# A change to a kernel

A Trainium2 kernel in Tile for eight cores. Each change is traced through the code before it is run; then its result is given, and at the end why.

## The inputs

From the reference program:

~~~python
kernel_name = 'mk_adaln_d2_jaxref_r8_9ef1ff'
~~~

The reference program's inputs, by name, type and shape, before any split over the cores:

~~~text
L0_attn_x: bfloat16 [2, 1024, 128]
L0_attn_Wq: bfloat16 [128, 128]
L0_attn_bq: bfloat16 [128]
L0_attn_Wl: bfloat16 [128, 32]
L0_attn_bl: bfloat16 [32]
L0_attn_Wk: bfloat16 [32, 128]
L0_attn_bk: bfloat16 [128]
L0_attn_Wv: bfloat16 [32, 128]
L0_attn_bv: bfloat16 [128]
L0_attn_Wo: bfloat16 [128, 128]
L0_attn_bo: bfloat16 [128]
L0_ffn_router_w: bfloat16 [8, 128]
L0_ffn_w1_w: bfloat16 [8, 512, 128]
L0_ffn_w1_b: bfloat16 [8, 512]
L0_ffn_w2_w: bfloat16 [8, 128, 512]
L0_ffn_w2_b: bfloat16 [8, 128]
L0_ffn_wg_w: bfloat16 [8, 512, 128]
L0_ffn_wg_b: bfloat16 [8, 512]
L0_c: bfloat16 [2, 128]
L0_wmod: bfloat16 [128, 768]
L1_attn_Wq: bfloat16 [128, 128]
L1_attn_bq: bfloat16 [128]
L1_attn_Wk: bfloat16 [128, 128]
L1_attn_bk: bfloat16 [128]
L1_attn_Wv: bfloat16 [128, 128]
L1_attn_bv: bfloat16 [128]
L1_attn_Wo: bfloat16 [128, 128]
L1_attn_bo: bfloat16 [128]
L1_ffn_shared_w1: bfloat16 [512, 128]
L1_ffn_shared_w2: bfloat16 [128, 512]
L1_ffn_experts_w1: bfloat16 [8, 512, 128]
L1_ffn_experts_w2: bfloat16 [8, 128, 512]
L1_ffn_gate_w: bfloat16 [8, 128]
L1_c: bfloat16 [2, 128]
L1_wmod: bfloat16 [128, 768]
~~~

## The kernel

This version passes the check below.

~~~python
import math
from concourse import mybir
import concourse.bass as bass
from concourse.kernels.custom_comms.mesh import tile_mesh_allgather_device
F32 = mybir.dt.float32
BF = mybir.dt.bfloat16
ACT = mybir.ActivationFunctionType
ALU = mybir.AluOpType
AX = mybir.AxisListType
GROUPS = [list(range(8))]
H = 16
SCALE = 8 ** -0.5
LIMIT = 60.0
NA = 4
I32 = mybir.dt.int32
def input_shard_spec():
    return {
        "L0_attn_x": ("core_a", None, None),
        "L0_c": ("core_a", None),
        "L1_c": ("core_a", None),
    }
def kernel(tc, ins, outs):
    nc = tc.nc
    V, S, P, T = nc.vector, nc.scalar, nc.gpsimd, nc.tensor
    out = outs[0]
    with tc.sbuf_pool(name="sb", bufs=1) as sb, \
            tc.sbuf_pool(name="wk", bufs=2) as wk, \
            tc.psum_pool(name="psc", bufs=2) as psc, \
            tc.psum_pool(name="psb", bufs=2) as psb, \
            tc.psum_pool(name="psm", bufs=2) as psm:
        EN = mybir.EngineType
        zz = sb.tile([128, 512], BF, name="zz")
        idb = sb.tile([128, 128], BF, name="idb")
        idf = sb.tile([128, 128], F32, name="idf")
        hm = sb.tile([128, H], F32, name="hm")
        hmb16 = sb.tile([128, H], BF, name="hmb16")
        ones = sb.tile([1, 512], BF, name="ones")
        epst = sb.tile([128, 1], F32, name="epst")
        vx = sb.tile([128, 8, H, 9], BF, name="vx")
        P.memset(epst[:], 1e-5)
        mh = sb.tile([128, 1], F32, name="mh")
        P.memset(mh[:], -0.5)
        tiny = sb.tile([128, 1], F32, name="tiny")
        P.memset(tiny[:], 1e-30)
        ee = sb.tile([128, 1], F32, name="ee")
        P.memset(ee[:], math.e)
        P.memset(idb[:], 0.0)
        P.affine_select(out=idb[:], in_=idb[:], pattern=[[-1, 128]], compare_op=ALU.not_equal,
                        fill=1.0, base=0, channel_multiplier=1)
        P.memset(hm[:], 1.0)
        P.affine_select(out=hm[:], in_=hm[:], pattern=[[-8, H]], compare_op=ALU.is_ge,
                        fill=0.0, base=0, channel_multiplier=1)
        P.affine_select(out=hm[:], in_=hm[:], pattern=[[8, H]], compare_op=ALU.is_ge,
                        fill=0.0, base=7, channel_multiplier=-1)
        hms = sb.tile([128, H], F32, name="hms")
        P.tensor_scalar(hms[:], hm[:], SCALE, None, ALU.mult)
        def load(name, shape, eng, view=None, dst=None):
            t = dst
            if t is None:
                t = sb.tile(shape, BF, name="w_" + name)
                t = t[:]
            src = ins[name]
            if view == "col":
                src = src[:].unsqueeze(1)
            elif view == "cT":
                src = src[0:1, :].rearrange("o d -> d o")
            elif len(src.shape) == 1:
                src = src[:].unsqueeze(0)
            else:
                src = src[:, :]
            eng.dma_start(out=t, in_=src)
            return t
        SQ, AQ, PQ = nc.sync, nc.scalar, nc.gpsimd
        xk = sb.tile([128, 8, 128], BF, name="xk")
        xsrc = ins["L0_attn_x"][0].rearrange("(p t) d -> p t d", p=128)
        SQ.dma_start(out=xk[:], in_=xsrc)
        cT = [load("L0_c", [128, 1], AQ, "cT"), None]
        wmod = [load("L0_wmod", [128, 768], AQ), None]
        tc.keep_in_program_order(S.preload_act_table_set("natural_log_exp_and_others"))
        Wl0 = load("L0_attn_Wl", [128, 32], SQ)
        Wkv0 = sb.tile([32, 2, 128], BF, name="Wkv0")
        load("L0_attn_Wk", None, SQ, dst=Wkv0[:, 0, :])
        load("L0_attn_Wv", None, SQ, dst=Wkv0[:, 1, :])
        Wq0 = load("L0_attn_Wq", [128, 128], SQ)
        bq0 = load("L0_attn_bq", [128, 1], SQ, "col")
        bl0 = load("L0_attn_bl", [32, 1], SQ, "col")
        bv0 = load("L0_attn_bv", [128, 1], SQ, "col")
        Wo0 = load("L0_attn_Wo", [128, 128], SQ)
        bo0 = load("L0_attn_bo", [1, 128], SQ)
        rw0 = load("L0_ffn_router_w", [8, 128], SQ)
        cT[1] = load("L1_c", [128, 1], SQ, "cT")
        wmod[1] = load("L1_wmod", [128, 768], SQ)
        P.memset(vx[:, :, :, 8:9], 1.0)
        P.memset(idf[:], 0.0)
        P.affine_select(out=idf[:], in_=idf[:], pattern=[[-1, 128]], compare_op=ALU.not_equal,
                        fill=1.0, base=0, channel_multiplier=1)
        wgT = sb.tile([128, 1, 4096], BF, name="wgT")
        w1T = sb.tile([128, 1, 4096], BF, name="w1T")
        w2T = sb.tile([128, 4, 1024], BF, name="w2T")
        v1T = sb.tile([128, 1, 4608], BF, name="v1T")
        v2T = sb.tile([128, 4, 1152], BF, name="v2T")
        tr = SQ.dma_start_transpose
        tr(out=wgT[:], in_=ins["L0_ffn_wg_w"][:, :, :].rearrange("e f d -> (e f) d"))
        tr(out=w1T[:], in_=ins["L0_ffn_w1_w"][:, :, :].rearrange("e f d -> (e f) d"))
        tr(out=w2T[:], in_=ins["L0_ffn_w2_w"][:, :, :].rearrange("e d f -> (e d) f"))
        tr(out=v1T[:, :, 0:512], in_=ins["L1_ffn_shared_w1"][:, :])
        tr(out=v1T[:, :, 512:4608], in_=ins["L1_ffn_experts_w1"][:, :, :].rearrange("e f d -> (e f) d"))
        tr(out=v2T[:, :, 0:128], in_=ins["L1_ffn_shared_w2"][:, :])
        tr(out=v2T[:, :, 128:1152], in_=ins["L1_ffn_experts_w2"][:, :, :].rearrange("e d f -> (e d) f"))
        mods = [None, None]
        def modulation(l):
            e = sb.tile([128, 1], F32, name=f"ce{l}")
            S.activation(e[:], cT[l], ACT.Exp, scale=-1.0)
            yield
            V.tensor_scalar(e[:], e[:], 1.0, None, ALU.add)
            yield
            V.reciprocal(e[:], e[:])
            yield
            scf = sb.tile([128, 1], F32, name=f"scf{l}")
            V.tensor_tensor(scf[:], cT[l], e[:], ALU.mult)
            yield
            sc = sb.tile([128, 2], BF, name=f"sc{l}")
            V.tensor_copy(sc[:, 0:1], scf[:])
            yield
            V.tensor_tensor(sc[:, 1:2], scf[:], sc[:, 0:1], ALU.subtract)
            yield
            pm = psm.tile([128, 4, 2], F32, name="pm", tag="m")
            for i, ch in enumerate((0, 1, 3, 4)):
                T.matmul(pm[:, i, :], wmod[l][:, ch * 128:(ch + 1) * 128], sc[:], start=True, stop=True)
            yield
            mcol = sb.tile([128, 4], F32, name=f"mcol{l}")
            V.reduce_sum(mcol[:], pm[:], axis=AX.X)
            yield
            V.tensor_scalar(mcol[:].rearrange("p (a b) -> p a b", b=2)[:, :, 1], mcol[:].rearrange("p (a b) -> p a b", b=2)[:, :, 1],
                            1.0, None, ALU.add)
            mods[l] = (mcol, sc)
            yield
        def gates(l):
            mcol, sc = mods[l]
            scb = sb.tile([128, 2, 128], BF, name=f"scb{l}")
            V.tensor_copy(scb[:], sc[:].unsqueeze(2).to_broadcast([128, 2, 128]))
            yield
            pg = psm.tile([128, 2, 128], F32, name="pg", tag="m")
            for i, ch in enumerate((2, 5)):
                for j in range(2):
                    T.matmul(pg[:, i, :], scb[:, j, :], wmod[l][:, ch * 128:(ch + 1) * 128],
                             start=(j == 0), stop=(j == 1))
            gr = sb.tile([128, 2, 128], F32, name=f"gr{l}")
            V.tensor_copy(gr[:], pg[:])
            sg = sb.tile([128, 2, 128], F32, name=f"sg{l}")
            V.tensor_scalar(sg[:], gr[:], 0.0, 2.0, ALU.is_ge, ALU.mult)
            mg = sb.tile([128, 2, 128], F32, name=f"mg{l}")
            V.scalar_tensor_tensor(mg[:], gr[:], -1.0, gr[:], ALU.mult, ALU.max)
            V.tensor_scalar(mg[:], mg[:], 0.25, None, ALU.max)
            gab = sb.tile([128, 2, 128], F32, name=f"gab{l}")
            V.scalar_tensor_tensor(gab[:], sg[:], -1.0, mg[:], ALU.add, ALU.mult)
            mods[l] = (mcol, gab)
        st = sb.tile([128, 8, 6], F32, name="st0")
        mv = sb.tile([128, 8, 2], F32, name="mv0")
        r0 = sb.tile([128, 8], F32, name="r0")
        xnT = sb.tile([128, 8, 128], BF, name="xnT")
        kts = [sb.tile([128, 512], BF, name=f"kT{i}") for i in range(2)]
        xf = xnT[:].rearrange("p a b -> p (a b)")
        def warm(n):
            for _ in range(n):
                w = psc.tile([128, 512], F32, name="warm", tag="sc")
                T.matmul(w[:], zz[:, 0:128], zz[:], start=True, stop=True)
        nb = sb.tile([128, 8], F32, name="nb0")
        def stats(h):
            for i in range(h * 4, h * 4 + 4):
                V.bn_stats(st[:, i, :], xk[:, i, :])
                yield
            for i in range(h * 4, h * 4 + 4):
                V.bn_aggr(mv[:, i, :], st[:, i, :])
            sl = slice(h * 4, h * 4 + 4)
            S.activation(r0[:, sl], mv[:, sl, 1], ACT.Ln, bias=epst[:])
            S.activation(r0[:, sl], r0[:, sl], ACT.Exp, scale=-0.5)
            yield
        def normed(i, eng):
            xn = wk.tile([128, 128], BF, name="xn", bufs=8)
            if eng is S:
                S.activation(xn[:], xk[:, i, :], ACT.Identity, scale=r0[:, i:i + 1], bias=nb[:, i:i + 1])
            else:
                eng.tensor_scalar(xn[:], xk[:, i, :], mv[:, i, 0:1], r0[:, i:i + 1], ALU.subtract, ALU.mult)
            return xn
        region = tc.manual_schedule(engines={EN.PE, EN.DVE, EN.Activation})
        with region:
            V.memset(zz[:], 0.0)
            warm(6)
            pidp = nc.tensor.partition_id()
            own = nc.tensor.snap((pidp % 4) * 128)
            pidv = nc.vector.partition_id()
            V.memset(ones[:], 1.0)
            V.tensor_copy(hmb16[:], hm[:])
            warm(2)
            m0 = modulation(0)
            s0 = stats(0)
            for _ in range(5):
                next(m0)
                next(s0)
            next(m0)
            next(m0)
            pwl = psm.tile([32, 128], BF, name="pwl", tag="m")
            T.transpose(pwl[:], Wl0, idb[:])
            warm(2)
            wlT = sb.tile([32, 128], BF, name="wlT")
            wkv = sb.tile([128, 2, 128], BF, name="wkv")
            wq = sb.tile([128, 128], BF, name="wq")
            s1 = stats(1)
            next(s1)
            next(s1)
            next(s1)
            V.scalar_tensor_tensor(nb[:, 0:4], mv[:, 0:4, 0], -1.0, r0[:, 0:4], ALU.mult, ALU.mult)
            xns = [normed(0, P), normed(1, V), normed(2, S), normed(3, S)]
            V.tensor_copy(wlT[:], pwl[:])
            next(s1)
            next(s1)
            next(m0)
            next(m0)
            pkv = psm.tile([128, 256], F32, name="pkvw", tag="m")
            T.matmul(pkv[:], wlT[:], Wkv0[:].rearrange("p a b -> p (a b)"), start=True, stop=True)
            px0 = psb.tile([128, 4, 128], BF, name="px", tag="ptx")
            for t in range(4):
                T.transpose(px0[:, t, :], xns[t][:], idb[:])
            mcol0 = mods[0][0]
            V.tensor_scalar(wkv[:].rearrange("p a b -> p (a b)"), pkv[:], mcol0[:, 1:2], None, ALU.mult)
            S.copy(xnT[:, 0:4, :], px0[:])
            V.scalar_tensor_tensor(nb[:, 4:8], mv[:, 4:8, 0], -1.0, r0[:, 4:8], ALU.mult, ALU.mult)
            V.tensor_scalar(wq[:], Wq0, mcol0[:, 1:2], None, ALU.mult)
            sab = sb.tile([128, 1], BF, name="sab")
            V.tensor_copy(sab[:], mcol0[:, 0:1])
            xns = [normed(4, V), normed(5, V), normed(6, V), normed(7, S)]
            pcq = psm.tile([128, 1], F32, name="pcq", tag="m")
            T.matmul(pcq[:], Wq0, sab[:], start=True, stop=True)
            cq = sb.tile([128, 1], F32, name="cq")
            V.tensor_tensor(cq[:], pcq[:], bq0, ALU.add)
            pk0 = psc.tile([128, 512], F32, name="pk", tag="sc")
            T.matmul(pk0[:], wkv[:, 0, :], xf[:, 0:512], start=True, stop=True)
            S.copy(kts[0][:], pk0[:])
            qT = sb.tile([128, 2, 128], BF, name="qT")
            def project_q(s):
                p = psm.tile([128, 128], F32, name="pq", tag="m")
                T.matmul(p[:], wq[:], xf[:, bass.ds(own + s * 512, 128)], start=True, stop=True)
                return p
            pq0 = project_q(0)
            pvs = [psb.tile([128, 4, H, 8], F32, name="pvv", tag="ptx")]
            for i in range(4):
                T.matmul(pvs[0][:, i].rearrange("p h d -> p (h d)"), xnT[:, i, :], wkv[:, 1, :], start=True, stop=True)
            px1 = psb.tile([128, 4, 128], BF, name="px", tag="ptx")
            for t, xn in enumerate(xns):
                T.transpose(px1[:, t, :], xn[:], idb[:])
            S.copy(xnT[:, 4:8, :], px1[:])
            qms = {}
            def mask_q(h, s0=0, s1=2):
                t = sb.tile([128, s1 - s0, 128], BF, name=f"qm{h}_{s0}")
                V.tensor_scalar(t[:], qT[:, s0:s1, :], hm[:, h:h + 1], None, ALU.mult)
                for s in range(s0, s1):
                    qms[s, h] = t[:, s - s0, :]
            def scores(s, h, sc=None, js=range(8)):
                if sc is None:
                    sc = psc.tile([128, 8, 128], F32, name="sc", tag="sc")
                for j in js:
                    T.matmul(sc[:, j, :], kts[j // 4][:, (j % 4) * 128:(j % 4) * 128 + 128], qms[s, h],
                             start=True, stop=True)
                return sc
            for h in range(2):
                t = sb.tile([128, 128], BF, name=f"qa{h}")
                V.tensor_scalar(t[:], pq0[:], cq[:], hms[:, h:h + 1], ALU.add, ALU.mult)
                qms[0, h] = t[:]
            V.tensor_scalar(qT[:, 0, :], pq0[:], cq[:], SCALE, ALU.add, ALU.mult)
            scs = [scores(0, 0, js=range(4))]
            pk1 = psm.tile([128, 512], F32, name="pk", tag="m")
            T.matmul(pk1[:], wkv[:, 0, :], xf[:, 512:1024], start=True, stop=True)
            scs.append(scores(0, 1, js=range(4)))
            V.tensor_copy(kts[1][:], pk1[:])
            pts = [wk.tile([128, 8, 128], BF, name="pt", bufs=3) for _ in range(2)]
            for h in range(2):
                S.activation(pts[h][:, 0:4, :], scs[h][:, 0:4, :], ACT.Exp)
            mask_q(2, 0, 1)
            pq1 = project_q(1)
            pvs.append(psb.tile([128, 4, H, 8], F32, name="pvv", tag="ptx"))
            for i in range(4):
                T.matmul(pvs[1][:, i].rearrange("p h d -> p (h d)"), xnT[:, 4 + i, :], wkv[:, 1, :], start=True, stop=True)
            for h in range(2):
                scores(0, h, scs[h], range(4, 8))
                S.activation(pts[h][:, 4:8, :], scs[h][:, 4:8, :], ACT.Exp)
            scs.append(scores(0, 2, scs[0]))
            V.tensor_copy(vx[:, 0:4, :, 0:8], pvs[0][:])
            V.tensor_copy(vx[:, 4:8, :, 0:8], pvs[1][:])
            V.tensor_scalar(qT[:, 1, :], pq1[:], cq[:], SCALE, ALU.add, ALU.mult)
            for h in range(3, 5):
                mask_q(h)
            def masks():
                for h in range(5, H):
                    mask_q(h)
                    if h > 5 or h % 2:
                        yield
                for h in range(3):
                    mask_q(h, 1)
                yield
            w2b = load("L0_ffn_w2_b", [8, 128], PQ)
            Wq1 = load("L1_attn_Wq", [128, 128], PQ)
            Wk1 = load("L1_attn_Wk", [128, 128], PQ)
            Wv1 = load("L1_attn_Wv", [128, 128], PQ)
            Wo1 = load("L1_attn_Wo", [128, 128], PQ)
            bq1 = load("L1_attn_bq", [1, 128], PQ)
            bk1 = load("L1_attn_bk", [1, 128], PQ)
            bv1 = load("L1_attn_bv", [1, 128], PQ)
            bo1 = load("L1_attn_bo", [1, 128], PQ)
            rw1 = load("L1_ffn_gate_w", [8, 128], PQ)
            bgr = sb.tile([128, 128], BF, name="bgr")
            P.memset(bgr[:], 0.0)
            PQ.dma_start(out=bgr[0:32, :], in_=ins["L0_ffn_wg_b"][:, :].rearrange("e (c f) -> (e c) f", f=128))
            b1r = sb.tile([128, 128], BF, name="b1r")
            P.memset(b1r[:], 0.0)
            PQ.dma_start(out=b1r[0:32, :], in_=ins["L0_ffn_w1_b"][:, :].rearrange("e (c f) -> (e c) f", f=128))
            x1 = [sb.tile([128, 128], F32, name=f"x1{i}") for i in range(2)]
            h2f = [sb.tile([128, 128], F32, name=f"h2f{i}") for i in range(2)]
            h2a = sb.tile([128, 128], BF, name="h2a")
            h2b = sb.tile([128, 2, 128], BF, name="h2b")
            gate0 = [sb.tile([128, 8], F32, name=f"gate0{i}") for i in range(2)]
            oTs = [sb.tile([128, 128], BF, name=f"oT{i}") for i in range(2)]
            on = sb.tile([128, 2, H, 8], BF, name="on")
            flag = sb.tile([1, 1], I32, name="flag")
            late = {}
            def mod_T(x, mcol, ca, hf, s, early=False):
                st = wk.tile([128, 6], F32, name="mst")
                mv = wk.tile([128, 2], F32, name="mmv")
                V.bn_stats(st[:], x)
                V.bn_aggr(mv[:], st[:])
                r = wk.tile([128, 1], F32, name="mr")
                V.tensor_scalar(r[:], mv[:, 1:2], 1e-5, None, ALU.add)
                P.tensor_tensor(r[:], r[:], mh[:], ALU.pow)
                yield
                xn = wk.tile([128, 128], F32, name="mxn")
                V.tensor_scalar(xn[:], x, mv[:, 0:1], r[:], ALU.subtract, ALU.mult)
                yield
                p = psm.tile([128, 128], F32, name="pmt", tag="m")
                T.transpose(p[:], xn[:], idf[:])
                if not early:
                    yield
                    S.activation(h2b[:, s, :], p[:], ACT.Identity, scale=mcol[:, ca + 1:ca + 2], bias=mcol[:, ca:ca + 1])
                V.tensor_scalar(hf, p[:], mcol[:, ca + 1:ca + 2], mcol[:, ca:ca + 1], ALU.mult, ALU.add)
                if early:
                    P.tensor_copy(h2a[:], hf)
                    P.tensor_copy(h2b[:, s, :], hf)
                yield
            def route(hf, rTt, gate, renorm, early=False):
                p = psm.tile([128, 8], F32, name="pr", tag="m")
                T.matmul(p[:], hf, rTt[:], start=True, stop=True)
                lg = wk.tile([128, 8], F32, name="lg")
                V.tensor_copy(lg[:], p[:])
                m8 = wk.tile([128, 8], F32, name="m8")
                V.max(m8[:], lg[:])
                ex = wk.tile([128, 8], F32, name="ex")
                sm = wk.tile([128, 1], F32, name="sm")
                V.tensor_scalar(ex[:], lg[:], m8[:, 0:1], None, ALU.subtract)
                if early:
                    yield
                    S.activation(ex[:], ex[:], ACT.Exp)
                elif renorm:
                    th = wk.tile([128, 8], F32, name="th")
                    S.activation(th[:], ex[:], ACT.Tanh, scale=0.5)
                    V.tensor_scalar(ex[:], th[:], -1.0, 1.0, ALU.mult, ALU.add)
                    V.reciprocal(ex[:], ex[:])
                    V.scalar_tensor_tensor(ex[:], th[:], 1.0, ex[:], ALU.add, ALU.mult)
                else:
                    P.tensor_tensor(ex[:], ee[:].to_broadcast([128, 8]), ex[:], ALU.pow)
                yield
                mk = wk.tile([128, 8], F32, name="mk")
                V.scalar_tensor_tensor(mk[:], lg[:], m8[:, 1:2], ex[:], ALU.is_ge, ALU.mult)
                V.reduce_sum(sm[:], (mk if renorm else ex)[:], axis=AX.X)
                if not early:
                    yield
                V.reciprocal(sm[:], sm[:])
                if not early:
                    yield
                V.tensor_scalar(gate, mk[:], sm[:], None, ALU.mult)
            def normalise(po, s):
                rl = wk.tile([128, H], F32, name="rl")
                V.reciprocal(rl[:], po[:, :, 8])
                V.tensor_tensor(on[:, s], po[:, :, 0:8], rl[:].unsqueeze(2).to_broadcast([128, H, 8]), ALU.mult)
            def attn_out(s, early=False):
                pt2 = psm.tile([128, 128], BF, name="pot", tag="m")
                T.transpose(pt2[:], on[:, s].rearrange("p h d -> p (h d)"), idb[:])
                oT = oTs[s]
                V.tensor_copy(oT[:], pt2[:])
                yield
                pw = psm.tile([128, 128], F32, name="pw", tag="m")
                T.matmul(pw[:], oT[:], late["Wog0"][:], start=True, stop=False)
                T.matmul(pw[:], ones[:, 0:128], late["bog0"][:], start=False, stop=True)
                if not early:
                    yield
                V.tensor_tensor(x1[s][:], pw[:], xk[:, bass.ds((pidv % 4) + 4 * s, 1), :].rearrange("p o d -> p (o d)"), ALU.add)
                yield from mod_T(x1[s][:], mcol0, 2, h2f[s][:], s, early)
                yield from route(h2f[s][:], late["rT0"], gate0[s][:], False, early)
            def rT(rw, nm):
                p = psm.tile([128, 8], BF, name="prt", tag="m")
                T.transpose(p[:], rw, idb[0:8, 0:8])
                t = sb.tile([128, 8], F32, name=nm)
                V.tensor_copy(t[:], p[:])
                return t
            def scale(w2, n, l):
                gb = sb.tile([128, 128], BF, name=f"gb16{l}")
                V.tensor_copy(gb[:], mods[l][1][:, 1, :])
                yield
                for c in range(4):
                    w = w2[:, c, :].rearrange("p (e d) -> p e d", d=128)
                    V.tensor_tensor(w, w, gb[:].unsqueeze(1).to_broadcast([128, n, 128]), ALU.mult)
                    yield
            def scales():
                yield from scale(w2T, 8, 0)
                yield from scale(v2T, 9, 1)
            def side():
                yield
                [*gates(0)]
                gab = mods[0][1]
                late["Wog0"] = wg = sb.tile([128, 128], BF, name="wog0")
                V.tensor_tensor(wg[:], Wo0, gab[:, 0, :], ALU.mult)
                sq = sb.tile([128, 1280], BF, name="sq")
                P.tensor_tensor(sq[:, 0:256], qT[:].rearrange("p a b -> p (a b)"), qT[:].rearrange("p a b -> p (a b)"), ALU.mult)
                for i in range(2):
                    P.tensor_tensor(sq[:, 256 + i * 512:768 + i * 512], kts[i][:], kts[i][:], ALU.mult)
                yield
                p = psm.tile([32, 1], F32, name="plat", tag="m")
                T.matmul(p[:], Wl0, sab[:], start=True, stop=True)
                lat0 = sb.tile([32, 1], BF, name="lat0")
                V.tensor_tensor(lat0[:], p[:], bl0, ALU.add)
                yield
                yield
                p = psm.tile([128, 1], F32, name="pcv", tag="m")
                T.matmul(p[:], Wkv0[:, 1, :], lat0[:], start=True, stop=True)
                cv = sb.tile([128, 1], BF, name="cv")
                V.tensor_tensor(cv[:], p[:], bv0, ALU.add)
                yield
                p = psm.tile([1, 128], F32, name="pcb", tag="m")
                T.matmul(p[:], cv[:], Wo0, start=True, stop=True)
                br = sb.tile([1, 128], F32, name="br")
                V.tensor_tensor(br[:], p[:], bo0, ALU.add)
                late["bog0"] = bg = sb.tile([1, 128], BF, name="bog0")
                V.tensor_tensor(bg[:], br[:], gab[0:1, 0, :], ALU.mult)
                yield
                mx = sb.tile([H, 3], F32, name="mx")
                for i, (a, n) in enumerate(((0, 256), (256, 512), (768, 512))):
                    p = psm.tile([H, n], F32, name="pb", tag="m")
                    T.matmul(p[:], hmb16[:], sq[:, a:a + n], start=True, stop=True)
                    V.reduce_max(mx[:, i:i + 1], p[:], axis=AX.X)
                    yield
                V.tensor_tensor(mx[:, 1:2], mx[:, 1:2], mx[:, 2:3], ALU.max)
                V.tensor_tensor(mx[:, 0:1], mx[:, 0:1], mx[:, 1:2], ALU.mult)
                yield
                p = psm.tile([1, H], F32, name="pbt", tag="m")
                T.transpose(p[:], mx[:, 0:1], idf[0:H, 0:H])
                b1 = sb.tile([1, 1], F32, name="bnd")
                V.reduce_max(b1[:], p[:], axis=AX.X)
                V.tensor_scalar(flag[:], b1[:], LIMIT * LIMIT, None, ALU.is_lt)
                m1 = modulation(1)
                for _ in range(6):
                    next(m1)
                yield
                [*m1]
                yield
                g1 = gates(1)
                next(g1)
                yield
                [*g1]
                gab = mods[1][1]
                late["Wog1"] = wg = sb.tile([128, 128], BF, name="wog1")
                V.tensor_tensor(wg[:], Wo1, gab[:, 0, :], ALU.mult)
                late["bog1"] = bg = sb.tile([1, 128], BF, name="bog1")
                V.tensor_tensor(bg[:], bo1, gab[0:1, 0, :], ALU.mult)
                yield
                late["rT0"] = rT(rw0, "rT0")
                w2bg = sb.tile([8, 128], BF, name="w2bg")
                late["w2bg"] = w2bg
                V.tensor_tensor(w2bg[:], w2b, mods[0][1][0:8, 1, :], ALU.mult)
                yield
                late["rT1"] = rT(rw1, "rT1")
                yield
                late["bcol"] = bcol = sb.tile([128, 2, 32], F32, name="bcol")
                for i, t in enumerate((bgr, b1r)):
                    p = psm.tile([128, 32], BF, name="pbc", tag="m")
                    T.transpose(p[:], t[0:32, :], idb[0:32, 0:32])
                    V.tensor_copy(bcol[:, i, :], p[:])
                    yield
            def chain_a():
                yield
                yield
                for _ in attn_out(0, True):
                    yield
                    yield
            units = [(e, 0, 0) for e in range(NA)] + [(e, 1, 0) for e in range(NA)]
            units += [(e, 2, c) for e in range(NA, 8) for c in (0, 2)]
            gls, pls, hhs = {}, {}, {}
            def gl_bias(i):
                return units[i][1] < 2 or units[i][2] == 0
            def po_(i):
                return 512 if units[i][1] < 2 and i % 2 and i > 1 else 0
            def pl_bias(i):
                return i < NA
            def up(i, alloc=True, gl=True, pl=True):
                e, k, c = units[i]
                n = 256 if k == 2 else 128
                h2 = h2a[:] if k == 0 else h2b[:, 1, :] if k == 1 else h2b[:].rearrange("p a b -> p (a b)")
                m = 512 // n
                def mm(dst, w, b, c, m, bias):
                    if bias:
                        T.matmul(dst, b[:], idb[:, e * 4 + c:e * 4 + c + m].unsqueeze(2).to_broadcast([128, m, n]),
                                 start=True, stop=False)
                    for q in range(m):
                        f0 = e * 512 + (c + q) * 128
                        T.matmul(dst[:, q * n:q * n + n], w[:, 0, f0:f0 + 128], h2, start=not bias,
                                 stop=not bias or q == m - 1)
                if alloc and gl:
                    gls[i] = psb.tile([128, 512], F32, name="pgl", tag="ptx")
                if alloc and pl:
                    share = c or po_(i)
                    pls[i] = pls[i - 1] if share else psc.tile([128, 1024], F32, name="pl", tag="sc")
                if gl:
                    mm(gls[i][:], wgT, bgr, c, m, gl_bias(i))
                if pl and c == 0:
                    mm(pls[i][:, po_(i):po_(i) + 4 * n], w1T, b1r, 0, 4, pl_bias(i))
            groups = [(s, h) for s in range(2) for h in range(H)]
            pos = []
            extra = [masks(), side()]
            for g, (s, h) in enumerate(groups):
                if h == 0:
                    po = psb.tile([128, H, 9], F32, name="po", tag="ptx")
                    pos.append(po)
                if g < 2:
                    pt = pts[g]
                else:
                    pt = wk.tile([128, 8, 128], BF, name="pt", bufs=3)
                    S.activation(pt[:], scs[g][:], ACT.Exp)
                if g == 1:
                    scs.append(scores(*groups[3], scs[1]))
                elif 0 < g < 30:
                    scs.append(scores(*groups[g + 2]))
                elif g == 30:
                    up(0)
                for j in range(8):
                    T.matmul(po[:, h, :], pt[:, j, :], vx[:, j, h, :], start=(j == 0), stop=(j == 7))
                if h == H - 1:
                    normalise(po, s)
                    if s == 0:
                        extra.append(chain_a())
                        extra.append(scales())
                for x in list(extra):
                    next(x, None)
                if g == 22:
                    safe = nc.values_load(flag[0:1, 0:1], min_val=0, max_val=1)
        with tc.If(safe == 0):
            vxf = vx[:].rearrange("p j h d -> p j (h d)")
            onf = on[:].rearrange("p s h d -> p (s h d)")
            sc = pls[0]
            po = psm.tile([128, 9], F32, name="pof", tag="m")
            pp = psm.tile([128, 8, 128], BF, name="ppf", tag="m")
            for s in range(2):
                with tc.For_i(0, H) as h:
                    qh = wk.tile([128, 128], BF, name="qh")
                    V.tensor_scalar(qh[:], qT[:, s, :], hm[:, bass.ds(h, 1)], None, ALU.mult)
                    for j in range(2):
                        T.matmul(sc[:, j * 512:j * 512 + 512], qh[:], kts[j][:], start=True, stop=True)
                    m = wk.tile([128, 1], F32, name="fm_")
                    V.reduce_max(m[:], sc[:], axis=AX.X)
                    V.tensor_scalar(m[:], m[:], -1.0, None, ALU.mult)
                    pe = wk.tile([128, 8, 128], BF, name="pt", bufs=3)
                    S.activation(pe[:].rearrange("p a b -> p (a b)"), sc[:], ACT.Exp, bias=m[:])
                    for j in range(8):
                        T.transpose(pp[:, j, :], pe[:, j, :], idb[:])
                    pt = wk.tile([128, 8, 128], BF, name="pt", bufs=3)
                    V.tensor_copy(pt[:], pp[:])
                    for j in range(8):
                        T.matmul(po[:, 0:9], pt[:, j, :], vxf[:, j, bass.ds(h * 9, 9)], start=(j == 0), stop=(j == 7))
                    rf = wk.tile([128, 1], F32, name="rf")
                    V.reciprocal(rf[:], po[:, 8:9])
                    V.tensor_scalar(onf[:, bass.ds(h * 8 + s * 128, 8)], po[:, 0:8], rf[:], None, ALU.mult)
            for _ in attn_out(0, True):
                pass
            up(0, False)
        Wog1, bog1, rT1, bcol = late["Wog1"], late["bog1"], late["rT1"], late["bcol"]
        gT = [sb.tile([8, 128], BF, name=f"gT{i}") for i in range(2)]
        acc = [sb.tile([128, 128], F32, name=f"acc{i}") for i in range(2)]
        accp = [sb.tile([128, 128], F32, name=f"accp{i}") for i in range(2)]
        def bias2():
            for s in range(2):
                p = psm.tile([8, 128], F32, name="pgt", tag="m")
                T.transpose(p[:], gate0[s][:], idf[:])
                V.tensor_copy(gT[s][:], p[:])
                yield
            for s in range(2):
                p = psm.tile([128, 128], F32, name="pb2", tag="m")
                T.matmul(p[:], gT[s][:], late["w2bg"][:], start=True, stop=True)
                V.tensor_tensor(acc[s][:], p[:], x1[s][:], ALU.add)
                P.tensor_tensor(accp[s][:], accp[s][:], acc[s][:], ALU.add)
                yield
        peo = {}
        x2 = sb.tile([128, 2, 128], F32, name="x2")
        def down(i):
            e, k, c = units[i]
            if k == 2 and c == 0:
                return
            for s in (0, 1) if k == 2 else (k,):
                o = s * 128 if k == 2 else 0
                peo[i, s] = p = psm.tile([128, 128], F32, name="peo", tag="m")
                for q in range(4):
                    T.matmul(p[:], hhs[i][:, q, o:o + 128], w2T[:, q, e * 128:(e + 1) * 128],
                             start=(q == 0), stop=(q == 3))
        def gated(i):
            e = units[i][0]
            for s in range(2):
                if (i, s) not in peo:
                    continue
                p = peo[i, s]
                g = gate0[s][:, e:e + 1]
                if e == 7:
                    V.scalar_tensor_tensor(x2[:, s, :], p[:], g, accp[s][:], ALU.mult, ALU.add)
                elif e == 0:
                    S.activation(accp[s][:], p[:], ACT.Copy, scale=g)
                else:
                    t = wk.tile([128, 128], F32, name="dn", bufs=4)
                    S.activation(t[:], p[:], ACT.Copy, scale=g)
                    P.tensor_tensor(accp[s][:], accp[s][:], t[:], ALU.add)
        mcol1, gab1 = mods[1]
        with tc.manual_schedule(engines={EN.PE, EN.DVE, EN.Activation, EN.Pool}):
            chain_b = attn_out(1)
            bias = bias2()
            up(1, gl=False)
            next(chain_b)
            up(1, pl=False)
            next(chain_b)
            hooks = {(0, 1): [chain_b], (1, 1): [chain_b], (2, 0): [chain_b], (2, 1): [chain_b], (3, 1): [chain_b],
                     (5, 1): [chain_b] * 3, (8, 2): [bias], (9, 2): [bias], (11, 2): [bias], (12, 2): [bias]}
            def hook(i, j):
                for x in hooks.get((i, j), ()):
                    next(x, None)
            ys = {}
            def gelu(i):
                e, k, c = units[i]
                ys[i] = y = wk.tile([128, 512], BF, name="y", bufs=4)
                n = 256 if k == 2 else 128
                if gl_bias(i):
                    S.activation(y[:], gls[i][:], ACT.Gelu)
                else:
                    for q in range(2):
                        b = e * 4 + c + q
                        S.activation(y[:, q * n:q * n + n], gls[i][:, q * n:q * n + n], ACT.Gelu, bias=bcol[:, 0, b:b + 1])
            for i, (e, k, c) in enumerate(units):
                if i not in ys:
                    gelu(i)
                y, n = ys[i], 256 if k == 2 else 128
                hook(i, 0)
                hhs[i] = hhs[i - 1] if c else wk.tile([128, 4, n], BF, name=f"hh{n}", bufs=5 if k < 2 else 4)
                if pl_bias(i):
                    V.tensor_tensor(hhs[i][:].rearrange("p a b -> p (a b)"), pls[i][:, po_(i):po_(i) + 512], y[:], ALU.mult)
                else:
                    for q in range(512 // n):
                        b = e * 4 + c + q
                        V.scalar_tensor_tensor(hhs[i][:, c + q, :], pls[i][:, po_(i) + (c + q) * n:po_(i) + (c + q) * n + n],
                                               bcol[:, 1, b:b + 1], y[:, q * n:q * n + n], ALU.add, ALU.mult)
                        hook(i, 2 + q)
                if i == 2:
                    gelu(3)
                hook(i, 1)
                if i > 2:
                    gated(i - 3)
                if i > 1:
                    down(i - 2)
                if i + 2 < len(units):
                    up(i + 2)
            n = len(units)
            gated(n - 3)
            down(n - 1)
            gated(n - 1)
            hmb = hm[:].unsqueeze(2).to_broadcast([128, H, 8])
            v1 = sb.tile([128, 2, 129], BF, name="v1")
            P.memset(v1[:], 1.0)
            evr = sb.tile([128, 8, 9], F32, name="evr")
            pay = sb.tile([128, 9], F32, name="pay")
            def flat(t):
                return t[:].rearrange("p a b -> p (a b)")
            def rows(p, w, h, bias):
                T.matmul(flat(p), ones[:, 0:128], bias.unsqueeze(1).to_broadcast([1, 2, 128]), start=True, stop=False)
                yield
                for s in range(2):
                    T.matmul(p[:, s, :], h[s][:], w, start=False, stop=(s == 1))
                yield
            tc.keep_in_program_order(S.preload_act_table_set("natural_log_exp_and_others"))
            pk1 = psm.tile([128, 2, 128], F32, name="pk1", tag="m")
            pv1 = psm.tile([128, 2, 128], F32, name="pv1", tag="m")
            warm(8)
            st = sb.tile([128, 2, 6], F32, name="n3st")
            mv = sb.tile([128, 2, 2], F32, name="n3mv")
            r = sb.tile([128, 2], F32, name="n3r")
            for s in range(2):
                V.bn_stats(st[:, s, :], x2[:, s, :])
            for s in range(2):
                V.bn_aggr(mv[:, s, :], st[:, s, :])
            S.activation(r[:], mv[:, :, 1], ACT.Ln, bias=epst[:])
            S.activation(r[:], r[:], ACT.Exp, scale=-0.5)
            kk = None
            h3 = []
            for s in range(2):
                xn = sb.tile([128, 128], F32, name=f"n3xn{s}")
                V.tensor_scalar(xn[:], x2[:, s, :], mv[:, s, 0:1], r[:, s:s + 1], ALU.subtract, ALU.mult)
                p = psb.tile([128, 128], F32, name="pt3", tag="ptx")
                T.transpose(p[:], xn[:], idf[:])
                h = sb.tile([128, 128], BF, name=f"h3{s}")
                if s == 0:
                    S.activation(h[:], p[:], ACT.Identity, scale=mcol1[:, 1:2], bias=mcol1[:, 0:1])
                    kk, vv = rows(pk1, Wk1, h3, bk1), rows(pv1, Wv1, h3, bv1)
                    next(kk)
                    next(vv)
                else:
                    V.tensor_scalar(h[:], p[:], mcol1[:, 1:2], mcol1[:, 0:1], ALU.mult, ALU.add)
                h3.append(h)
            next(kk)
            next(vv)
            pq1 = psc.tile([128, 256], F32, name="pq1", tag="sc")
            T.matmul(pq1[:], bq1, ones[:, 0:256], start=True, stop=False)
            for s in range(2):
                T.matmul(pq1[:, s * 128:s * 128 + 128], Wq1, h3[s][:], start=False, stop=(s == 1))
            w = psc.tile([128, 512], F32, name="warm", tag="sc")
            for _ in range(3):
                T.matmul(w[:], zz[:, 0:128], zz[:], start=True, stop=True)
            def feat(nm, p):
                t = sb.tile([128, 256], F32, name=nm + "e")
                u = sb.tile([128, 256], F32, name=nm + "r")
                f = sb.tile([128, 256], BF, name=nm)
                S.activation(t[:], p, ACT.Exp)
                S.activation(u[:], p, ACT.Relu)
                yield f
                V.scalar_tensor_tensor(f[:], t[:], 1.0, u[:], ALU.min, ALU.add)
                yield
            fk, fq = feat("kf", flat(pk1)), feat("qf", pq1[:])
            kf = next(fk)
            V.tensor_copy(v1[:, :, 0:128], pv1[:])
            qf = next(fq)
            next(fk)
            pkv = psm.tile([128, 129], F32, name="pkv", tag="m")
            for s in range(2):
                T.matmul(pkv[:], kf[:, s * 128:s * 128 + 128], v1[:, s, :], start=(s == 0), stop=(s == 1))
            bd = sb.tile([128, H, 8], F32, name="bd")
            V.tensor_tensor(bd[:], pkv[:, 0:128].rearrange("p (h m) -> p h m", h=H), hmb, ALU.mult)
            V.tensor_copy(pay[:, 8:9], pkv[:, 128:129])
            V.reduce_sum(pay[:, 0:8], bd[:].rearrange("p h m -> p m h"), axis=AX.X)
            next(fq)
            tile_mesh_allgather_device(tc, evr[:], pay[:], "R p f -> S p R f", replica_groups=GROUPS)
            warm(6)
            kvs = sb.tile([128, 9], F32, name="kvs")
            V.reduce_sum(kvs[:], evr[:, bass.ds((pidv // 4) * 4, 4), :].rearrange("p r f -> p f r"), axis=AX.X)
            kvd = sb.tile([128, H, 8], BF, name="kvd")
            kvn = sb.tile([128, H, 8], BF, name="kvn")
            V.tensor_scalar(kvd[:], hmb, kvs[:, 8:9], None, ALU.mult)
            V.tensor_tensor(kvn[:], kvs[:, 0:8].unsqueeze(1).to_broadcast([128, H, 8]), hmb, ALU.mult)
            pden = psb.tile([128, 256], F32, name="pden", tag="ptx")
            pnum = psb.tile([128, 256], F32, name="pnum", tag="ptx")
            T.matmul(pden[:], flat(kvd), qf[:], start=True, stop=True)
            T.matmul(pnum[:], flat(kvn), qf[:], start=True, stop=True)
            dm = sb.tile([128, 256], F32, name="dm")
            S.activation(dm[:], pden[:], ACT.Ln, bias=tiny[:])
            S.activation(dm[:], dm[:], ACT.Exp, scale=-1.0)
            tc.keep_in_program_order(S.preload_act_table_set("silu_and_others"))
            pws, x3, h4f, h4b, mvs, rs = [], [], [], [], [], []
            for s in range(2):
                pw = psm.tile([128, 128], F32, name="pw1", tag="m")
                T.matmul(pw[:], ones[:, 0:128], bog1[:], start=True, stop=False)
                pws.append(pw)
            warm(3)
            for s in range(2):
                o = sb.tile([128, 128], BF, name=f"oT1{s}")
                V.scalar_tensor_tensor(o[:], dm[:, s * 128:s * 128 + 128], 1e6, pnum[:, s * 128:s * 128 + 128],
                                       ALU.min, ALU.mult)
                T.matmul(pws[s][:], o[:], Wog1[:], start=False, stop=True)
            warm(7)
            for s in range(2):
                x = sb.tile([128, 128], F32, name=f"x3{s}")
                V.tensor_tensor(x[:], pws[s][:], x2[:, s, :], ALU.add)
                st = sb.tile([128, 6], F32, name=f"n4st{s}")
                mv = sb.tile([128, 2], F32, name=f"n4mv{s}")
                r = sb.tile([128, 1], F32, name=f"n4r{s}")
                V.bn_stats(st[:], x[:])
                V.bn_aggr(mv[:], st[:])
                V.tensor_scalar(r[:], mv[:, 1:2], 1e-5, None, ALU.add)
                P.tensor_tensor(r[:], r[:], mh[:], ALU.pow)
                x3.append(x)
                mvs.append(mv)
                rs.append(r)
            p4 = []
            for s in range(2):
                xn = sb.tile([128, 128], F32, name=f"n4xn{s}")
                V.tensor_scalar(xn[:], x3[s][:], mvs[s][:, 0:1], rs[s][:], ALU.subtract, ALU.mult)
                p = psb.tile([128, 128], F32, name="pt4", tag="ptx")
                T.transpose(p[:], xn[:], idf[:])
                b = sb.tile([128, 128], BF, name=f"h4b{s}")
                S.activation(b[:], p[:], ACT.Identity, scale=mcol1[:, 3:4], bias=mcol1[:, 2:3])
                p4.append(p)
                h4b.append(b)
            gate1 = sb.tile([128, 2, 8], F32, name="gate1")
            def route1():
                for s in range(2):
                    f = sb.tile([128, 128], F32, name=f"h4f{s}")
                    V.tensor_scalar(f[:], p4[s][:], mcol1[:, 3:4], mcol1[:, 2:3], ALU.mult, ALU.add)
                    h4f.append(f)
                p = psm.tile([128, 2, 8], F32, name="pr1", tag="m")
                for s in range(2):
                    T.matmul(p[:, s, :], h4f[s][:], rT1[:], start=True, stop=True)
                lg, m8, d, mk = [sb.tile([128, 2, 8], F32, name="r1" + n) for n in ("lg", "m8", "d", "mk")]
                md = sb.tile([128, 2, 1], F32, name="r1md")
                V.tensor_copy(lg[:], p[:])
                for s in range(2):
                    V.max(m8[:, s, :], lg[:, s, :])
                V.tensor_tensor(md[:], m8[:, :, 0:1], m8[:, :, 1:2], ALU.add)
                V.tensor_tensor(mk[:], lg[:], m8[:, :, 1:2].to_broadcast([128, 2, 8]), ALU.is_ge)
                V.scalar_tensor_tensor(d[:], md[:].to_broadcast([128, 2, 8]), -0.5, lg[:], ALU.mult, ALU.add)
                S.activation(d[:], d[:], ACT.Tanh)
                V.tensor_scalar(mk[:], mk[:], 0.5, None, ALU.mult)
                V.scalar_tensor_tensor(gate1[:], d[:], 1.0, mk[:], ALU.add, ALU.mult)
            pairs = [(0, 1), (2, 3), (4, 5), (6, 7), (8,)]
            work = [(s, pr) for s in range(2) for pr in pairs]
            acc1 = sb.tile([128, 2, 2, 128], F32, name="acc1")
            yb = sb.tile([128, 2, 128], BF, name="yb")
            def up1(s, pr):
                ph = psc.tile([128, len(pr), 4, 128], F32, name="ph", tag="sc")
                for i, e in enumerate(pr):
                    for c in range(4):
                        f0 = e * 512 + c * 128
                        T.matmul(ph[:, i, c, :], v1T[:, 0, f0:f0 + 128], h4b[s][:], start=True, stop=True)
                hs = wk.tile([128, len(pr), 4, 128], BF, name="hs1", bufs=4)
                S.activation(hs[:], ph[:], ACT.Silu)
                return hs
            def down1(s, pr, hs):
                for i, e in enumerate(pr):
                    p = psm.tile([128, 128], F32, name="peo1", tag="m") if e % 2 else \
                        psb.tile([128, 128], F32, name="peo2", tag="ptx")
                    for c in range(4):
                        T.matmul(p[:], hs[:, i, c, :], v2T[:, c, e * 128:(e + 1) * 128],
                                 start=(c == 0), stop=(c == 3))
                    a, g = acc1[:, s, e % 2, :], gate1[:, s, e - 1:e]
                    if e == 0:
                        V.tensor_tensor(a, p[:], x3[s][:], ALU.add)
                    elif e == 1:
                        V.tensor_scalar(a, p[:], g, None, ALU.mult)
                    else:
                        V.scalar_tensor_tensor(yb[:, s, :] if e == 8 else a, p[:], g, a, ALU.mult, ALU.add)
                    if e == 7:
                        V.tensor_tensor(acc1[:, s, 0, :], acc1[:, s, 0, :], a, ALU.add)
            hss = [up1(*work[0]), up1(*work[1])]
            route1()
            for i, w in enumerate(work):
                if i + 2 < len(work):
                    hss.append(up1(*work[i + 2]))
                down1(*w, hss[i])
        every = sb.tile([128, 2, 8, 128], BF, name="every")
        ov = out[:, :, :].rearrange("b (p s q) d -> p b s (q d)", q=4, p=128)
        for s in range(2):
            tile_mesh_allgather_device(tc, every[:, s], yb[:, s, :], "R p f -> S p R f", replica_groups=GROUPS)
        for s in range(2):
            nc.sync.dma_start(out=ov[:, :, s, :], in_=every[:, s].rearrange("p (b q) d -> p b (q d)", b=2))
~~~

## The check

Each version is built for the chip and then run in the instruction-level simulator with its race detector on. The run must end, and the outputs must be finite and agree with the reference within bounds. A version can fail by a data race, a semaphore race, a deadlock, NaN or inf, wrong values, a read of memory that it has not written, or a refusal by the build. The simulator fills memory that was never written with NaN and refuses most reads of bytes that still belong to an earlier tile. Tile gives a tile its slot at its first write; tiles of one tag take their slots in the order in which the code first writes them, while other ready work may be reordered; a deadlock over slots is found when the kernel is built.

## Change 1, to the kernel above

~~~diff
--- before.py
+++ after.py
@@ -586,12 +586,13 @@
             for s in range(2):
                 p = psm.tile([8, 128], F32, name="pgt", tag="m")
                 T.transpose(p[:], gate0[s][:], idf[:])
-                V.tensor_copy(gT[s][:], p[:])
+                S.copy(gT[s][:], p[:])
                 yield
             for s in range(2):
                 p = psm.tile([128, 128], F32, name="pb2", tag="m")
                 T.matmul(p[:], gT[s][:], late["w2bg"][:], start=True, stop=True)
-                V.tensor_tensor(acc[s][:], p[:], x1[s][:], ALU.add)
+                S.copy(acc[s][:], p[:])
+                P.tensor_tensor(accp[s][:], accp[s][:], x1[s][:], ALU.add)
                 P.tensor_tensor(accp[s][:], accp[s][:], acc[s][:], ALU.add)
                 yield
         peo = {}
~~~

### Trace

1. Hunks, in order.
   - `bias2`, first loop: evacuation of `pgt` (tag "m", pool `psm`, `bufs=2`) into `gT[s]` (BF, SBUF) moves from V to S.
   - `bias2`, second loop: `acc[s] = p + x1[s]` on V becomes `S.copy(acc[s][:], p[:])` from `pb2` (tag "m"), plus a new Pool add `accp[s] += x1[s]` before the existing `accp[s] += acc[s]`.

2. Operand legality. ScalarE reads PSUM fp32 and writes SBUF in BF or F32, both allowed. The Pool add touches only `accp` and `x1`, both F32 in SBUF, so the rule in the Trainium skill's PSUM page that GpSimd has no PSUM access is met. Closed.

3. Is `accp[s]` written before the new add? The unit list is 0..3 = (e,0,0), 4..7 = (e,1,0), 8 = (4,2,0), 9 = (4,2,2), 10/11 for e=5, 12/13 for e=6, 14/15 for e=7. `gated(i - 3)` calls `gated(0)` at i=3, where `e == 0` writes `accp[0]`, and `gated(4)` at i=7 writes `accp[1]`. The `bias` hooks are (8,2), (9,2), (11,2), (12,2), so the new adds come at i=11 and i=12. The value is initialised by then, and Tile orders the Pool read-after-write. Closed by `S.activation(accp[s][:], p[:], ACT.Copy, scale=g)`.

4. Are the values unchanged? `accp + x1 + p` equals `accp + (p + x1)` apart from fp32 rounding. `x2` reads `accp` at `e == 7`, in `gated(15)`, after both bias adds. Closed.

5. Which instruction frees each "m" slot, and does it come earlier on ACT than anything waiting for that slot? The region is `tc.manual_schedule(engines={EN.PE, EN.DVE, EN.Activation, EN.Pool})`, so ACT and PE follow the written order. Call the two slots A and B.
   - i=6: `down(4)` writes peo[4,1] in A. i=7: `gated(4)` reads A, then `down(5)` writes peo[5,1] in B.
   - i=8: hook (8,2) writes `pgt` 0 in A, already freed; S copies it. `gated(5)` frees B, and `down(6)` writes A, which that copy freed first.
   - i=9: `pgt` 1 takes B, freed by `gated(5)` at i=8; S copies it. `gated(6)` frees A, and `down(7)` writes B, which that copy freed first.
   - i=10: `gated(7)` frees B; `down(8)` returns at `if k == 2 and c == 0`.
   - i=11: hook (11,2) writes `pb2` 0 in A; the new `S.copy` frees it. `gated(8)` finds no peo. `down(9)`, with k=2 and c=2, writes peo[9,0] in B and peo[9,1] in A. Both slots are now live.
   The first three hooks hold.

6. Trip i=12. `gelu(12)` is written, then the loop `for q in range(512 // n)` with n=256 reaches `hook(i, 2 + q)` at q=0, which is (12,2), the fourth step of `bias2`. It writes `pb2` 1, needing slot B from peo[9,0]. The reader of peo[9,0] is `S.activation(t[:], p[:], ACT.Copy, scale=g)` in `gated(9)`. That call is `gated(i - 3)` at i=12, written after the whole q loop and after `hook(i, 1)`.

7. Before the change, is this order harmless? PE waits at the `pb2` 1 matmul for ACT's `gated(9)`. ACT has only `gelu(12)` in front, whose input `up(12)` was issued at i=10. The stalled evacuation was on V, which `gated(9)` does not need. So ACT went on, B was freed, and PE and V resumed.

8. After the change, the ACT order at i=12 is `gelu(12)`, `S.copy(acc[1][:], p[:])`, then the `gated(9)` activations. The S copy waits for the `pb2` 1 matmul on PE. That matmul waits for slot B. Slot B waits for the `gated(9)` activation on peo[9,0], which stands behind the S copy on ACT. The cycle is S.copy → matmul → slot release → gated(9) → S.copy.

9. Could the cycle be avoided by another slot or order? `bufs=2`, with peo[9,1] in A also read only in `gated(9)`, so neither slot is free. ACT may not hoist `gated(9)` because Activation is in the manual set, and the Trainium skill's PSUM page also has ScalarE's queue strictly FIFO. No path remains.

10. Remaining places. `gT[s]` is still written before its matmul at i=11 or i=12. The Pool order x1-add then acc-add at i=11 needs only ACT's copy, with no loop. PSUM banks of live tiles are disjoint. No race or unwritten read was found.

11. Weighing. The only fault is the slot cycle at i=12, and it holds on every schedule, since all its edges are program order or slot reuse. The forecast is that the build's scheduler finds a deadlock over the "m" slots before any value is computed.

Verdict before the run: it deadlocks (chance of passing: 4 in 100).

### Result

The version deadlocked.

~~~text
concourse.bass_interp.DeadlockException: Deadlock detected!
Tile pb2_1637 (needed by I-1638, InstMatmult from kernel.py::593) is waiting for a slot of tag 'm' of pool 'psm' (bufs=2); all of that tag's slots are held by peo_1620, peo_1625.
If the tiles on a line above must be live at the same time, raise bufs= for their tag or give some of them another tag.
Core 0, ins I-1639, InstTensorCopy from kernel.py::594 deadlocked waiting for instruction I-1638, InstMatmult from kernel.py::593 to complete in instruction I-1639
Core 0, ins I-1641, InstTensorTensor from kernel.py::596 deadlocked waiting for instruction I-1639, InstTensorCopy from kernel.py::594 to complete in instruction I-1641
Core 0, ins I-1644, InstActivation from kernel.py::623 deadlocked waiting for instruction I-1639, InstTensorCopy from kernel.py::594 to start in instruction I-1644
Core 0, ins I-1645, InstTensorTensor from kernel.py::624 deadlocked waiting for instruction I-1644, InstActivation from kernel.py::623 to complete in instruction I-1645
Core 0, ins I-1645, InstTensorTensor from kernel.py::624 deadlocked waiting for instruction I-1641, InstTensorTensor from kernel.py::596 to start in instruction I-1645
Core 0, ins I-1647, InstActivation from kernel.py::623 deadlocked waiting for instruction I-1644, InstActivation from kernel.py::623 to start in instruction I-1647
Core 0, ins I-1648, InstTensorTensor from kernel.py::624 deadlocked waiting for instruction I-1647, InstActivation from kernel.py::623 to complete in instruction I-1648
Core 0, ins I-1648, InstTensorTensor from kernel.py::624 deadlocked waiting for instruction I-1641, InstTensorTensor from kernel.py::596 to complete in instruction I-1648
Core 0, ins I-1648, InstTensorTensor from kernel.py::624 deadlocked waiting for instruction I-1645, InstTensorTensor from kernel.py::624 to start in instruction I-1648
Core 0, ins I-1651, InstMatmult from kernels/kernel.
~~~

## Trying a fix

Steps 6 and 8 found it: pb2_1637 for I-1638 waits on peo_1620 and peo_1625, while activation I-1644 stands behind copy I-1639. The last message line is cut. The second pb2 must follow gated(9); moving its hook keeps both ScalarE copies.

~~~diff
--- before.py
+++ after.py
@@ -632,5 +632,5 @@
             next(chain_b)
             hooks = {(0, 1): [chain_b], (1, 1): [chain_b], (2, 0): [chain_b], (2, 1): [chain_b], (3, 1): [chain_b],
-                     (5, 1): [chain_b] * 3, (8, 2): [bias], (9, 2): [bias], (11, 2): [bias], (12, 2): [bias]}
+                     (5, 1): [chain_b] * 3, (8, 2): [bias], (9, 2): [bias], (11, 2): [bias], (13, 2): [bias]}
             def hook(i, j):
                 for x in hooks.get((i, j), ()):
~~~

At i=12 `gated(9)` now reads both peo tiles with no later copy in front, and `down(10)` allocates nothing. At i=13 the second pb2 takes a free slot, and its copy precedes `down(11)`, which needs both slots. The Pool adds to `accp[1]` still precede `gated(15)`. The remaining risks are a hidden wait elsewhere and the changed rounding order, both small. Chance of passing: 93 in 100.

The patched version passed the check.

The pass confirms that the moved hook key removes the deadlock with both ScalarE copies and the Pool add kept; the patched version was not run on a chip. The patch cures the fault and gives up only the earlier place of one bias step. "The second pb2 must follow gated(9)" is too strict: at i=11, before `down(9)`, both slots are free too, so a second `[bias]` in (11, 2) would also serve, though untested.

## Why change 1 failed

The rule comes from the message and the code: `psm` has `bufs=2` for tag `m`, and when both slots are held, a new `m` tile waits until every use of one holder has run. Inside the `manual_schedule` set, a reader cannot pass an instruction written before it on its engine.

In the passing kernel the evacuation was on V, so ACT was free to run `gated(9)` and release the slots.

On a chip. The build stops while the instructions are being ordered, so no program exists and nothing reaches a chip.

The trace in hindsight. The forecast was right, and by the real cause. Step 6 decided it by placing the fourth `bias2` step at q=0 of i=12, before `gated(9)`, and step 8 closed the cycle. Step 11 is wrong in one detail: not all edges are program order or slot reuse, since the wait of `S.copy` for the `pb2` matmul is a data dependency. The cycle holds all the same.

Recounting the `m` tiles from i=6 gives peo for 4 and 5, `pgt`, peo for 6, `pgt`, peo for 7, `pb2`, two peo for 9, then `pb2`. That agrees with step 5.

The result confirms that exactly two peo tiles hold the tag, and that the first three hooks get through, since the blocked matmul is the second `pb2`. The patched version's pass supports steps 3 and 4, because it keeps the new Pool add. It showed no second fault.

To carry over. When the evacuation of a PSUM tile moves to another engine inside a manually ordered region, list the holders of its tag at that point and check that at least one slot can be released without any instruction written after the evacuation on the new engine, directly or through another engine's wait. One holder with a later reader does no harm while another slot is free: at i=8 `peo` of unit 5 is read only in the later `gated(5)`, and `pgt` still finds a slot.
